# A change to a kernel

A Trainium2 kernel in Tile for eight cores. Each change is traced through the code before it is run; then its result is given, and at the end why.

## The inputs

From the reference program:

~~~python
kernel_name = 'mk_conv_preact_d1_conv_nhwc256_de0d3d'
~~~

The reference program's inputs, by name, type and shape, before any split over the cores:

~~~text
x: bfloat16 [4, 64, 64, 256]
L0_conv_coarse: bfloat16 [4, 32, 32, 256]
L0_conv_attend_w: bfloat16 [256, 256]
L0_conv_select_w: bfloat16 [256, 256]
L0_conv_offset_w: bfloat16 [512, 512]
L0_conv_om_w: bfloat16 [3, 3, 512, 216]
L0_conv_om_b: bfloat16 [216]
L0_conv_dcn_w: bfloat16 [3, 3, 256, 256]
L0_conv_dcn_b: bfloat16 [256]
~~~

## The kernel

This version passes the check below.

~~~python
from contextlib import ExitStack
import ml_dtypes
import numpy as np
import concourse.bass as bass
import concourse.tile as tile
from concourse import mybir
from concourse.libnrt import (
    PhysicalAddress,
    get_dma_mask_from_physical,
    logical_to_physical_core_id,
)
BF = mybir.dt.bfloat16
F32 = mybir.dt.float32
U16 = mybir.dt.uint16
ALU = mybir.AluOpType
ACTF = mybir.ActivationFunctionType
PSUM = bass.MemoryType.PSUM
SP = mybir.EngineType.SP
POOL = mybir.EngineType.Pool
H = W = 64
C = 256
NG, NK = 8, 9
GK = NG * NK
HALF_ROWS = 32
TROWS, TCOLS = 50, 42
REACH = 8
WROWS = 24
WIN = WROWS * TCOLS
IDX_MAX = 22 * TCOLS + 40
FCOLS = 66
FMAX = 64 * FCOLS + 64
MAGIC = 12582912.0
NBLK = 8
OMS = 216 // 8
UPC = 6 * 64 + 6 * 32
def input_shard_spec():
    b = ("core_a", "core_b")
    return {
        "x": (b, None, None, None),
        "L0_conv_coarse": (b, None, None, None),
        "L0_conv_om_w": (None, None, None, ("core_a", "core_b", "hbm")),
    }
def _consts():
    bf = ml_dtypes.bfloat16
    p = np.arange(128)
    eye = np.eye(128, dtype=np.float32)
    perm = (p[:, None] == ((p % 8) * 16 + p // 8)[None, :]).astype(np.float32)
    mats = np.concatenate([eye, -TCOLS * perm, -perm], axis=1).astype(bf)
    hx = np.zeros((32, 64), np.float32)
    for u in range(64):
        i = u // 2
        o = i - 1 if u % 2 == 0 else i + 1
        hx[i, u] += 0.75
        hx[min(max(o, 0), 31), u] += 0.25
    def up_matrix(shift, lo, hi, first):
        m = np.zeros((4, 32, 6, 64), np.float32)
        n = np.zeros((4, 32, 6, 32), np.float32)
        for j in range(6):
            u = shift + j
            if u < lo or u >= hi:
                continue
            i = u // 2
            o = i - 1 if u % 2 == 0 else i + 1
            if lo == 0:
                o = min(max(o, 0), 31)
            for row, wt in ((i, 0.75), (o, 0.25)):
                m[row - first, :, j, :] += wt * hx
                n[row - first, :, j, :] += wt * np.eye(32, dtype=np.float32)
        return np.concatenate([m.reshape(128, 384), n.reshape(128, 192)], axis=1)
    mid = up_matrix(1 + 2 * 8, -100, 200, 8)
    ups = np.zeros((2, 2, 128, UPC), np.float32)
    ups[0, 0] = up_matrix(-3, 0, 64, 0)
    ups[1, 0] = mid
    ups[0, 1] = mid
    ups[1, 1] = up_matrix(32 + 27, 0, 64, 28)
    ups = np.concatenate([np.stack([mid, mid])[:, None], ups], axis=1)
    ups = ups.transpose(0, 2, 1, 3).reshape(2, 128, 3 * UPC).astype(bf)
    tab = np.zeros((2, 128, 20), np.float32)
    for h in range(2):
        for q in range(8):
            tab[h, :, q] = 32 * h + 4 * q + p // 32 + 1
        for s in range(2):
            tab[h, :, 8 + s] = 32 * s + p % 32 + 1
        tab[h, :, 10] = h
        tab[h, :, 11] = 1 - h
        ky = np.minimum(p // 8, 8) // 3 - 1
        for blk in range(8):
            rb, s = blk // 2, blk % 2
            start = 32 * h + 8 * rb + ky - REACH
            colbase = -1 if s == 0 else 23
            tab[h, :, 12 + blk] = IDX_MAX - ((63 - start) * TCOLS + 63 - colbase)
    grp = (p[:, None] // 8 == p[None, :] // 8).astype(np.float32) / (8.0 * H * W)
    kc = np.zeros((1, 216), np.float32)
    for ch in range(144):
        k = (ch // 2) % 9
        kc[0, ch] = (k // 3 - 1) if ch % 2 == 0 else (k % 3 - 1)
    hup = np.zeros((4, 32, 3, 2, 4, 32), np.float32)
    for kx in range(3):
        for sd in range(2):
            for c in range(32):
                u = 32 * sd + c + kx - 1
                if 0 <= u < 64:
                    for r in range(4):
                        hup[r, :, kx, sd, r, c] = hx[:, u]
    pair = np.zeros((8, 128, 8), np.float32)
    for r in range(8):
        pair[r, :, r // 2 * 2 : r // 2 * 2 + 2] = 1.0
    return mats, ups, tab, grp, kc.astype(bf), pair, hup.reshape(128, 768).astype(bf)
def kernel(tc, ins, outs):
    nc = tc.nc
    V, A, P, T, S = nc.vector, nc.scalar, nc.gpsimd, nc.tensor, nc.sync
    x, coarse = ins["x"], ins["L0_conv_coarse"]
    out = outs[0]
    mats_np, ups_np, tab_np, grp_np, kc_np, pair_np, hup_np = _consts()
    mats_d = nc.inline_tensor(mats_np, name="c_mats")
    ups_d = nc.inline_tensor(ups_np, name="c_ups")
    tab_d = nc.inline_tensor(tab_np, name="c_tab")
    grp_d = nc.inline_tensor(grp_np, name="c_grp")
    pair_d = nc.inline_tensor(pair_np, name="c_pair")
    hup_d = nc.inline_tensor(hup_np, name="c_hup")
    kc_d = nc.inline_tensor(kc_np, name="c_kc")
    group = [list(range(8))]
    recv = nc.dram_tensor("recv", [4, H, W, C], BF, kind="Internal")
    recv_far = nc.dram_tensor("recv_far", [4, H, W, C], BF, kind="Internal")
    iscr = [nc.dram_tensor(f"iscr{b}", [GK, 16, 32], U16, kind="Internal") for b in range(NBLK)]
    spid = S.partition_id()
    h = S.snap(spid % 2)
    with ExitStack() as top:
        const = top.enter_context(tc.tile_pool(name="const", bufs=1))
        wk = top.enter_context(tc.tile_pool(name="wk", bufs=1))
        wp3 = top.enter_context(tc.tile_pool(name="wp3", bufs=1))
        psp = top.enter_context(tc.tile_pool(name="psp", bufs=1, space=PSUM))
        mats = const.tile([128, 384], BF, name="mats")
        ident, mrow, mcol = mats[:, 0:128], mats[:, 128:256], mats[:, 256:384]
        tab = const.tile([128, 20], F32, name="tab")
        brow = const.tile([128, 216], BF, name="brow")
        ones = const.tile([128, 128], BF, name="ones")
        dcnb = const.tile([128, 2], BF, name="dcnb")
        sel = const.tile([128, 2, C], BF, name="sel")
        tabs = [
            const.tile([128, TROWS, TCOLS, 2], BF, name="tabL"),
            const.tile([128, TROWS, TCOLS, 2], BF, name="tabR"),
        ]
        Wf = const.tile([128, 2, 8, 2 * 9 * OMS], BF, name="Wf")
        Wd = const.tile([128, 9, 2, C], BF, name="Wd")
        xs = const.tile([128, 3, 2, 2, 34, 32], BF, name="xs")
        cv = const.tile([128, 2, 34, 32], BF, name="cv")
        zs = const.tile([128, 8, 8, 3, OMS], BF, name="zs")
        hup = const.tile([128, 3, 2, 128], BF, name="hup")
        fcx = const.tile([128, 16, C], BF, name="fcx")
        small = const.tile([128, 64], F32, name="small")
        reach = const.tile([128, 2 * NBLK], F32, name="reach")
        reachs = const.tile([128, 8, 1], F32, name="reachs")
        reach1 = const.tile([128, 1], F32, name="reach1")
        far = const.tile([128, 1], BF, name="far")
        farn = const.tile([128, 1], mybir.dt.int32, name="farn")
        def bank(name="ps"):
            return psp.tile([128, 512], F32, name=name, tag="ps", bufs=3)
        def zhalf(q, half, z):
            n = 0
            for c in range(2):
                for ky in range(3):
                    l = cv[:, c, 4 * q + ky : 4 * q + ky + 4, :].rearrange("p r c -> p (r c)")
                    w0 = (c * 9 + 3 * ky) * OMS
                    T.matmul(
                        z[:, 0 : 12 * OMS],
                        l,
                        Wf[:, 1, 4 * half : 4 * half + 4, w0 : w0 + 3 * OMS],
                        start=n == 0,
                        stop=n == 5,
                    )
                    n += 1
            A.copy(zs[:, q, 4 * half : 4 * half + 4].rearrange("p r k m -> p (r k m)"), z[:, 0 : 12 * OMS])
        def zquad(q):
            for half in range(2):
                zhalf(q, half, bank("z"))
        def conv_tile(b, t, om):
            rb, s = b // 2, b % 2
            o = om[:, t, 0:216]
            T.matmul(o, ones[:], brow[:], start=True, stop=False)
            for kx in range(3):
                T.matmul(o, hup[:, kx, s, :], zs[:, 2 * rb + t, :, kx, :], start=False, stop=False)
            for kt in range(2):
                for k in range(9):
                    r = 8 * rb + 4 * t + k // 3
                    l = xs[:, k % 3, kt, s, r : r + 4, :].rearrange("p r c -> p (r c)")
                    w0 = (kt * 9 + k) * OMS
                    T.matmul(o, l, Wf[:, 0, :, w0 : w0 + OMS], start=False, stop=kt == 1 and k == 8)
        def new_om():
            return psp.tile([128, 2, 256], F32, name="om", tag="om", bufs=2)
        class Prep:
            def __init__(self, b, om, whole=None):
                self.b, self.om, self.whole = b, om, whole
            def farthest(self):
                for i in range(2):
                    past = wk.tile([128, 2, 144], BF, name="past")
                    A.activation(
                        past[:],
                        self.om[:, :, 0:144],
                        ACTF.Relu,
                        bias=small[:, 40:41],
                        scale=1.0 - 2 * i,
                        accum_out=reach[:, 2 * self.b + i : 2 * self.b + i + 1],
                    )
            def coords_u(self, t):
                b, om = self.b, self.om
                rb, s = b // 2, b % 2
                if t == 0:
                    self.u = wk.tile([128, 2, GK, 2], F32, name="u")
                uv = self.u[:].rearrange("p t (k g) y -> p t k g y", g=NG)
                q = om[:, t, 0:144].rearrange("p (g k y) -> p k g y", k=NK, y=2)
                A.activation(uv[:, t, :, :, 0], q[:, :, :, 0], ACTF.Relu, bias=tab[:, 2 * rb + t : 2 * rb + t + 1])
                A.activation(uv[:, t, :, :, 1], q[:, :, :, 1], ACTF.Relu, bias=tab[:, 8 + s : 9 + s])
            def coords_v(self):
                self.v = wk.tile([128, 2, GK, 2], F32, name="v")
                A.activation(self.v[:], self.u[:], ACTF.Relu, bias=small[:, 32:33], scale=-1.0)
                self.m = wk.tile([128, 2, GK], BF, name="m")
                A.activation(
                    self.m[:].rearrange("p t (k g) -> p t k g", g=NG),
                    self.om[:, :, 144:216].rearrange("p t (g k) -> p t k g", k=NK),
                    ACTF.Sigmoid,
                )
            def coords(self):
                self.coords_u(0)
                self.coords_u(1)
                self.coords_v()
            def round(self):
                r = wk.tile([128, 2, GK, 2], F32, name="r")
                V.tensor_scalar(r[:], self.v[:], -0.5, MAGIC, ALU.add, ALU.add)
                self.nn = wk.tile([128, 2, 2, GK], BF, name="nn")
                A.activation(
                    self.nn[:].rearrange("p t y e -> p t e y"), r[:], ACTF.Identity, bias=small[:, 33:34]
                )
            def index(self):
                b, nn, row = self.b, self.nn, mrow
                origin, top = tab[0:GK, 12 + b : 13 + b], 35
                if self.whole is not None:
                    row, origin, top = self.whole, small[0:GK, 39:40], 37
                ip = bank("ip")
                for t in range(2):
                    o = ip[0:GK, 0:256].rearrange("p (l h) -> p l h", h=16)[:, :, 8 * t : 8 * t + 8]
                    T.matmul(o, nn[:, t, 0], row, start=True, stop=False)
                    T.matmul(o, nn[:, t, 1], mcol, start=False, stop=True)
                sidx = wk.tile([GK, 16, 16], F32, name="sidx")
                A.activation(
                    sidx[:],
                    ip[0:GK, 0:256].rearrange("p (l h) -> p l h", h=16),
                    ACTF.Relu,
                    bias=origin,
                    scale=-1.0,
                )
                self.ixt = wk.tile([GK, 16, 2, 16], U16, name="ixt")
                for y in range(2):
                    A.activation(
                        self.ixt[:, :, y], sidx[:], ACTF.Relu, bias=small[0:GK, top + y : top + y + 1], scale=-1.0
                    )
            def index_store(self):
                S.dma_start(out=iscr[self.b][:], in_=self.ixt[:].rearrange("e l y i -> e l (y i)"))
            def index_direct(self, lo, hi):
                if lo == 0:
                    self.ix = wk.tile([128, NK, 32], U16, name="ix", bufs=2)
                for k in range(lo, hi):
                    S.dma_start(
                        out=self.ix[:, k, :], in_=self.ixt[NG * k : NG * k + NG].rearrange("g l y i -> g l (y i)")
                    )
            def index_load(self):
                b = self.b
                self.ix = wk.tile([128, NK, 32], U16, name="ix", bufs=2)
                S.dma_start(out=self.ix[:], in_=iscr[b][:].rearrange("(k g) l i -> (g l) k i", g=NG))
            def frac(self):
                self.fr = wk.tile([128, 2, 2, GK], BF, name="fr")
                nv = self.nn[:].rearrange("p t y e -> p t e y")
                V.tensor_tensor(self.fr[:].rearrange("p t y e -> p t e y"), self.v[:], nv, ALU.subtract)
            def wy0(self):
                self.wy = wk.tile([128, 2, 2, GK], BF, name="wy")
                V.tensor_tensor(self.wy[:, :, 0], self.m[:], self.fr[:, :, 0], ALU.mult)
            def wy1(self):
                V.tensor_tensor(self.wy[:, :, 1], self.m[:], self.wy[:, :, 0], ALU.subtract)
            def w40(self):
                self.w4 = wk.tile([128, 2, 2, 2, GK], BF, name="w4")
                fx = self.fr[:, :, 1].unsqueeze(2).broadcast_to([128, 2, 2, GK])
                V.tensor_tensor(self.w4[:, :, 0], self.wy[:], fx, ALU.mult)
            def w41(self):
                V.tensor_tensor(self.w4[:, :, 1], self.wy[:], self.w4[:, :, 0], ALU.subtract)
            def weights(self):
                self.frac()
                self.wy0()
                self.wy1()
                self.w40()
                self.w41()
            def weights_t(self, both=False):
                self.wT = wk.tile([GK, 2, 512, 2], BF, name="wT", bufs=2)
                for y in range(2):
                    wp = bank("wp")
                    for xx in range(2):
                        for t in range(2):
                            o = wp[0:GK].rearrange("p (n x) -> p n x", x=2)[:, 128 * t : 128 * t + 128, xx]
                            T.matmul(o, self.w4[:, t, xx, y], ident, start=True, stop=True)
                    (V.tensor_copy if both and y else A.copy)(
                        self.wT[:, y], wp[0:GK].unsqueeze(2).broadcast_to([GK, 512, 2])
                    )
        def load_x(b):
            for t in range(2):
                r = 8 * (b // 2) + 4 * t
                S.dma_start(
                    out=fcx[:, 2 * b + t, :],
                    in_=x[0, bass.ds(h * 32 + r, 4), 32 * (b % 2) : 32 * (b % 2) + 32, :],
                )
        preps = {}
        w3s = {}
        def load_w(j, q=S):
            b, k3 = j // 3, j % 3
            if b >= NBLK:
                return
            w3 = w3s[j] = wp3.tile([128, 3, 2048], BF, name="w3", bufs=3)
            wT = preps[b].wT
            for kk in range(3):
                k = 3 * k3 + kk
                q.dma_start(
                    out=w3[:, kk],
                    in_=wT[NG * k : NG * k + NG]
                    .rearrange("g y n d -> g (y n d)")
                    .unsqueeze(1)
                    .broadcast_to([NG, 16, 2048]),
                )
        with ExitStack() as st:
            sp = st.enter_context(tc.tile_pool(name="start", bufs=1))
            attw = sp.tile([128, 2, C], BF, name="attw")
            offx = sp.tile([128, 2, 512], BF, name="offx")
            offc = sp.tile([128, 2, 512], BF, name="offc")
            omw = sp.tile([128, 9, 4 * OMS], BF, name="omw")
            wmine = sp.tile([128, 2, 2 * 9 * OMS], BF, name="wmine")
            selT = sp.tile([128, 2, C], BF, name="selT")
            grp = sp.tile([128, 128], F32, name="grp")
            mfb = sp.tile([128, 2], BF, name="mfb")
            part = sp.tile([128, 4], F32, name="part")
            parts = sp.tile([128, 8, 4], F32, name="parts")
            picked = sp.tile([128, 4, 8], F32, name="picked")
            pair = sp.tile([128, 8], F32, name="pair")
            xo = sp.tile([128, 16, 258], BF, name="xo")
            xh = sp.tile([128, C], BF, name="xh")
            sp.tile([128, 1312], BF, name="pad")
            xT = sp.tile([128, 2, 34, W], BF, name="xT")
            dg = sp.tile([128, 2, 128], F32, name="dg")
            AT = sp.tile([128, 4, 512], BF, name="AT")
            cg = sp.tile([128, 9, C], BF, name="cg")
            sp.tile([128, 1500], BF, name="pad2")
            ups = sp.tile([128, 3, UPC], BF, name="ups")
            manual = tc.manual_schedule(
                engines={mybir.EngineType.PE, mybir.EngineType.DVE, SP, mybir.EngineType.Activation, POOL}
            )
            st.enter_context(manual)
            V.memset(ones[:], 1.0)
            V.memset(brow[:], 0.0)
            V.memset(small[:, 32:33], 65.0)
            V.memset(small[:, 33:34], -MAGIC)
            V.memset(small[:, 40:41], 1.0 - REACH)
            V.memset(small[:, 22:24], -0.5)
            V.memset(small[:, 35:36], float(IDX_MAX))
            V.memset(small[:, 36:37], float(IDX_MAX + TCOLS))
            V.memset(xo[:, :, 0:1], 1.0)
            V.memset(xo[:, :, 257:258], 1.0)
            P.memset(xs[:, 0, :, 0, :, 0:1], 0.0)
            P.memset(xs[:, 2, :, 1, :, 31:32], 0.0)
            P.memset(tabs[0][:, :, 0, :], 0.0)
            P.memset(tabs[1][:, :, 41, :], 0.0)
            offw = ins["L0_conv_offset_w"]
            base = [(11, 0), (14, 0), (16, 1), (16, 4), (16, 7), (16, 10), (15, 13), (12, 16), (9, 19)]
            def load_coarse(g):
                mul, off = base[g]
                S.dma_start(
                    out=cgt(g),
                    in_=coarse[0, bass.ds(h * mul + off, 4), :, :].rearrange("r w c -> (r w) c"),
                )
            def cgt(g):
                return late[:, g - 3, :] if g in (3, 4) else cg[:, g, :]
            def load_ups(v):
                S.dma_start(
                    out=ups[:, v],
                    in_=ups_d[bass.ds(h, 1), :, v * UPC : v * UPC + UPC].rearrange("o p n -> (o p) n"),
                )
            S.dma_start(out=sel[:], in_=ins["L0_conv_select_w"].rearrange("(t p) f -> p t f", p=128))
            A.dma_start(out=mats[:], in_=mats_d[:, :])
            S.dma_start(out=offx[:], in_=offw[0:256, :].rearrange("(t p) f -> p t f", p=128))
            A.dma_start(out=omw[:], in_=ins["L0_conv_om_w"].rearrange("a b (p m) f -> p (a b) (m f)", m=4))
            S.dma_start(out=offc[:], in_=offw[256:512, :].rearrange("(p t) f -> p t f", t=2))
            S.dma_start(out=xh[:], in_=x[0, 31:33, :, :].rearrange("r w c -> (r w) c"))
            xown = x[0, bass.ds(h * 32, 32), :, :].rearrange("(i r) w c -> (r w) i c", r=2)
            for j in range(2):
                S.dma_start(out=xo[:, 8 * j : 8 * j + 8, 1:257], in_=xown[:, 8 * j : 8 * j + 8, :])
            A.activation(small[:, 34:35], small[:, 32:33], ACTF.Sigmoid)
            load_coarse(1)
            load_ups(1)
            load_coarse(2)
            load_ups(0)
            S.dma_start(out=tab[:], in_=tab_d[bass.ds(h, 1), :, :].rearrange("o p c -> (o p) c"))
            S.dma_start(out=pair[:], in_=pair_d[bass.ds(spid, 1), :, :].rearrange("o p c -> (o p) c"))
            load_coarse(0)
            S.dma_start(out=grp[:], in_=grp_d[:, :])
            S.dma_start(out=attw[:], in_=ins["L0_conv_attend_w"].rearrange("(t p) f -> p t f", p=128))
            S.dma_start(out=brow[0:1, :], in_=ins["L0_conv_om_b"][:].unsqueeze(0))
            S.dma_start(out=brow[1:2, :], in_=kc_d[:, :])
            S.dma_start(out=hup[:], in_=hup_d[:, :].rearrange("p (k s c) -> p k s c", k=3, s=2))
            S.dma_start(out=dcnb[:], in_=ins["L0_conv_dcn_b"].rearrange("(h p) -> p h", p=128))
            for f in range(2):
                ps = bank()
                for c in range(2):
                    T.matmul(ps[:, c * 128 : c * 128 + 128], sel[:, c, f * 128 : f * 128 + 128], ident, start=True, stop=True)
                V.tensor_copy(selT[:, f, :], ps[:, 0:256])
            for m in range(4):
                ps = bank()
                for f in range(2):
                    T.matmul(ps[:, 0:256], offx[:, f, m:512:4], selT[:, f, :], start=f == 0, stop=f == 1)
                (A.copy if m % 2 else V.tensor_copy)(AT[:, m, 0:256], ps[:, 0:256])
            with tc.collective(replica_groups=group, shared_outs=[Wf[:], parts[:]], sems=3) as wcc:
                for half in range(2):
                    if half == 1:
                        for m in range(4):
                            ps = bank()
                            for c in range(2):
                                T.matmul(
                                    ps[:, c * 128 : c * 128 + 128], offc[:, c, m:512:4], ident, start=True, stop=True
                                )
                            if m % 2:
                                A.mul(AT[:, m, 256:512], ps[:, 0:256], 2.0)
                            else:
                                V.tensor_scalar(AT[:, m, 256:512], ps[:, 0:256], 2.0, None, ALU.mult)
                    for c in range(2):
                        kt = 2 * half + c
                        ps = bank()
                        for m in range(4):
                            T.matmul(
                                ps[:, 0 : 9 * OMS],
                                AT[:, m, kt * 128 : kt * 128 + 128],
                                omw[:, :, m * OMS : m * OMS + OMS],
                                start=m == 0,
                                stop=m == 3,
                            )
                        (A.copy if c else V.tensor_copy)(
                            wmine[:, half, c * 9 * OMS : (c + 1) * 9 * OMS], ps[:, 0 : 9 * OMS]
                        )
                    wcc.remote_dma_broadcast_einops(
                        Wf[:, half], wmine[:, half], remote_sem=wcc.sems[half], repeat="R p f -> S p R f"
                    )
                def table(g, later=None):
                    v = {1: 1, 6: 2}.get(g, 0)
                    nr = 6 if g < 8 else 2
                    r0 = 6 * g
                    msk = tab[:, 10:11] if g == 0 else tab[:, 11:12] if g >= 7 else None
                    for c in range(2):
                        ps = bank()
                        T.matmul(ps[:, 0 : nr * 64], cgt(g)[:, c:C:2], ups[:, v, 0 : nr * 64], start=True, stop=True)
                        psv = ps[:, 0 : nr * 64].rearrange("p (r w) -> p r w", w=W)
                        o = tabs[0][:, r0 : r0 + nr, 1:42, c]
                        i = psv[:, :, 0:41]
                        if msk is None:
                            A.copy(o, i)
                        else:
                            A.activation(o, i, ACTF.Copy, scale=msk)
                        if later is None:
                            right(r0, nr, c, psv, msk)
                        else:
                            later.append((r0, nr, c, psv, msk))
                def right(r0, nr, c, psv, msk):
                    o = tabs[1][:, r0 : r0 + nr, 0:41, c]
                    i = psv[:, :, 23:64]
                    if msk is None:
                        V.tensor_copy(o, i)
                    else:
                        V.tensor_scalar(o, i, msk, None, ALU.mult)
                def vertical(g):
                    v = {1: 1, 6: 2}.get(g, 0)
                    r0 = 6 * g - 8
                    lo = max(-r0, 0)
                    ps = bank()
                    for c in range(2):
                        T.matmul(ps[:, 192 * c : 192 * c + 192], cgt(g)[:, c:C:2], ups[:, v, 384:UPC], start=True, stop=True)
                    A.copy(
                        cv[:, :, r0 + lo : r0 + 6, :],
                        ps[:, 0:384].rearrange("p (t r w) -> p t r w", t=2, w=32)[:, :, lo:6, :],
                    )
                gram = [psp.tile([128, 512], F32, name=f"gram{c}", tag="dp", bufs=2) for c in range(2)]
                def stats(t, i, first, last):
                    T.matmul(gram[0][:, 0:129], t[:, i, 1:129], t[:, i, 0:129], start=first, stop=last)
                    T.matmul(gram[1][:, 0:129], t[:, i, 129:257], t[:, i, 129:258], start=first, stop=last)
                ps = bank()
                for c in range(2):
                    T.matmul(ps[:, c * 128 : c * 128 + 128], xh[:, c * 128 : c * 128 + 128], ident, start=True, stop=True)
                for c in range(2):
                    V.tensor_copy(
                        xT[:, c, 0:34:33, :], ps[:, c * 128 : c * 128 + 128].rearrange("p (r w) -> p r w", w=W)
                    )
                for i2 in range(8):
                    ps = bank()
                    for q in range(2):
                        i = 2 * i2 + q
                        stats(xo, i, i == 0, i == 15)
                        for c in range(2):
                            T.matmul(
                                ps[:, c * 256 + q * 128 : c * 256 + q * 128 + 128],
                                xo[:, i, 1 + c * 128 : 129 + c * 128],
                                ident,
                                start=True,
                                stop=True,
                            )
                    for c in range(2):
                        (A.copy if c else V.tensor_copy)(
                            xT[:, c, 4 * i2 + 1 : 4 * i2 + 5, :],
                            ps[:, c * 256 : c * 256 + 256].rearrange("p (r w) -> p r w", w=W),
                        )
                for c in range(2):
                    d = 1 - c
                    V.tensor_tensor(dg[:, c], gram[c][:, d : d + 128], ident, ALU.mult)
                    A.copy(part[:, c : c + 1], gram[c][:, 128 * c : 128 * c + 1])
                for c in range(2):
                    V.tensor_reduce(part[:, 2 + c : 3 + c], dg[:, c], axis=mybir.AxisListType.X, op=ALU.add)
                wcc.remote_dma_broadcast_einops(parts[:], part[:], remote_sem=wcc.sems[2], repeat="R p f -> S p R f")
                vertical(1)
                vertical(2)
                dg2 = sp.tile([128, 2, 128], F32, name="dg")
                late = dg2[:].rearrange("p a b -> p (a b)").bitcast(BF).rearrange("p (g c) -> p g c", g=2)
                for g in (3, 4, 5):
                    load_coarse(g)
                load_ups(2)
                for g in (6, 7, 8):
                    load_coarse(g)
                for m in range(3):
                    S.dma_start(
                        out=Wd[:, 3 * m : 3 * m + 3],
                        in_=ins["L0_conv_dcn_w"][m].rearrange("k (p t) f -> p k t f", t=2),
                    )
            for half in (1, 0):
                wcc.wait_inc(wcc.sems[half], 16, acquire=[Wf[:, half]])
            wcc.wait_inc(wcc.sems[2], 16, acquire=[parts[:]])
            table(0)
            tr = []
            table(1, tr)
            zb = [psp.tile([128, 512], F32, name=f"z{n}", tag="dp", bufs=2) for n in range(2)]
            zb += [new_om().rearrange("p t c -> p (t c)") for n in range(2)]
            zhalf(0, 0, zb[0])
            V.tensor_tensor(
                picked[:],
                parts[:].rearrange("p r v -> p v r"),
                pair[:].unsqueeze(1).broadcast_to([128, 4, 8]),
                ALU.mult,
            )
            V.tensor_reduce(small[:, 0:4], picked[:], axis=mybir.AxisListType.X, op=ALU.add)
            pst = psp.tile([128, 2, C], F32, name="pst", tag="f", bufs=1).rearrange("p t c -> p (t c)")
            T.matmul(pst[:, 0:4], grp[:], small[:, 0:4], start=True, stop=True)
            mg, ex2 = small[:, 4:6], small[:, 6:8]
            zhalf(0, 1, zb[1])
            zhalf(1, 0, zb[2])
            V.tensor_copy(small[:, 4:8], pst[:, 0:4])
            var, rstd, mf, sg = small[:, 8:10], small[:, 10:12], small[:, 12:14], small[:, 14:16]
            sc, nb = small[:, 16:18], small[:, 18:20]
            V.tensor_tensor(var, mg, mg, ALU.mult)
            V.tensor_tensor(var, ex2, var, ALU.subtract)
            V.tensor_scalar(var, var, 1e-5, None, ALU.add)
            P.tensor_tensor(rstd, var, small[:, 22:24], ALU.pow)
            V.scalar_tensor_tensor(mf, small[:, 0:2], 1.0 / (H * W), mg, ALU.mult, ALU.subtract)
            V.tensor_tensor(mfb[:], mf, rstd, ALU.mult)
            for o in range(2):
                for c in range(2):
                    T.matmul(pst[:, 4 + o : 5 + o], attw[:, c, o * 128 : o * 128 + 128], mfb[:, c : c + 1], start=c == 0, stop=c == 1)
            zhalf(1, 1, zb[3])
            om0, om1 = new_om(), new_om()
            p0, p1 = preps[0], preps[1] = Prep(0, om0), Prep(1, om1)
            A.activation(sg, pst[:, 4:6], ACTF.Sigmoid)
            V.scalar_tensor_tensor(sc, sg, 1.0, rstd, ALU.add, ALU.mult)
            V.scalar_tensor_tensor(nb, mg, -1.0, sc, ALU.mult, ALU.mult)
            def normalized(s, c, lo, hi, eng):
                for kx in (1, 0, 2):
                    a = 32 * s + kx - 1
                    a0, a1 = max(a, 0), min(a + 32, 64)
                    o = xs[:, kx, c, s, lo:hi, a0 - a : a1 - a]
                    i = xT[:, c, lo:hi, a0:a1]
                    if eng is A:
                        A.activation(o, i, ACTF.Identity, bias=nb[:, c : c + 1], scale=sc[:, c : c + 1])
                    else:
                        eng.tensor_scalar(o, i, sc[:, c : c + 1], nb[:, c : c + 1], ALU.mult, ALU.add)
                if lo == 0 or hi == 34:
                    row, msk = (0, 10) if lo == 0 else (33, 11)
                    hv = xs[:, :, c, s, row, :]
                    if eng is A:
                        A.mul(hv, hv, tab[:, msk : msk + 1])
                    else:
                        eng.tensor_scalar(hv, hv, tab[:, msk : msk + 1], None, ALU.mult)
            normalized(0, 0, 0, 6, V)
            normalized(0, 1, 0, 6, A)
            normalized(1, 1, 0, 10, P)
            normalized(0, 0, 6, 10, V)
            normalized(0, 1, 6, 10, A)
            normalized(0, 1, 10, 34, P)
            normalized(1, 1, 10, 34, P)
            conv_tile(0, 0, om0)
            normalized(1, 0, 0, 10, V)
            for r in tr:
                right(*r)
            table(2)
            conv_tile(0, 1, om0)
            normalized(0, 0, 10, 34, V)
            p0.coords()
            table(3)
            p0.round()
            conv_tile(1, 0, om1)
            table(4)
            p0.index()
            p0.index_direct(0, 3)
            p0.weights()
            p0.weights_t(True)
            load_w(0, A)
            p0.index_direct(3, 9)
            load_w(1)
            load_w(2)
            table(5)
            table(6)
            table(7)
            table(8)
            normalized(1, 0, 10, 34, V)
            p0.farthest()
            conv_tile(1, 1, om1)
            for g in (3, 4, 5, 6):
                vertical(g)
            V.tensor_copy(small[:, 24:26], dcnb[:])
            p1.coords()
            p1.farthest()
            zquad(2)
        with ExitStack() as st:
            gp = st.enter_context(tc.tile_pool(name="gp", bufs=1, reuse_waits="tile"))
            depth = 3
            def gather(b, k3, whole=None):
                rb, s = b // 2, b % 2
                g3 = gp.tile([128, 3, 2048], BF, name="g3", bufs=depth)
                for kk in range(3):
                    k = 3 * k3 + kk
                    if whole is None:
                        r0 = (8 * rb + k // 3) * TCOLS
                        words = tabs[s][:].rearrange("p r c e -> p (r c e)").bitcast(F32)[:, r0 : r0 + WIN]
                    else:
                        words = whole[:].rearrange("p r c e -> p (r c e)").bitcast(F32)
                    P.indirect_copy(
                        g3[:, kk].bitcast(F32).rearrange("p (n e) -> p n e", e=2),
                        words.rearrange("p (n e) -> p n e", e=2),
                        preps[b].ix[:, k, :],
                        True,
                    )
                return g3
            def blend_taps(g3, w3):
                s3 = gp.tile([128, 3, 1024], BF, name="s3", bufs=depth)
                for kk in range(3):
                    V.tensor_tensor(g3[:, kk], g3[:, kk], w3[:, kk], ALU.mult)
                    V.tensor_tensor(s3[:, kk], g3[:, kk, 0:1024], g3[:, kk, 1024:2048], ALU.add)
                return s3
            def blend(g3, w3, xsum, between=None, between2=None):
                V.tensor_tensor(g3[:], g3[:], w3[:], ALU.mult)
                if between:
                    between()
                s3 = gp.tile([128, 3, 1024], BF, name="s3", bufs=depth)
                if xsum:
                    V.tensor_tensor(g3[:, :, 0:1024], g3[:, :, 0:1024], g3[:, :, 1024:2048], ALU.add)
                    if between2:
                        between2()
                    gv = g3[:, :, 0:1024].rearrange("p k (n x e) -> p k n x e", x=2, e=2)
                    o = s3[:, :, 0:512].rearrange("p k (n e) -> p k n e", e=2)
                    V.tensor_tensor(o, gv[:, :, :, 0], gv[:, :, :, 1], ALU.add)
                else:
                    V.tensor_tensor(s3[:], g3[:, :, 0:1024], g3[:, :, 1024:2048], ALU.add)
                return s3
            def dcn(dp, s3, k3, xsum):
                n = 1 if xsum else 2
                for kk in range(3):
                    for e in range(2):
                        for half in range(2):
                            for xx in range(n):
                                T.matmul(
                                    dp[:, half, :],
                                    Wd[:, 3 * k3 + kk, e, half * 128 : half * 128 + 128],
                                    s3[:, kk, 2 * xx + e : 512 * n : 2 * n],
                                    start=(k3 + kk + e + half + xx == 0),
                                    stop=(k3 == 2 and kk == 2 and e == 1 and half == 1 and xx == n - 1),
                                )
            def relu(dp):
                rr = wk.tile([128, 2, C], BF, name="rr", bufs=2)
                for half in range(2):
                    A.activation(rr[:, half], dp[:, half], ACTF.Relu, bias=small[:, 24 + half : 25 + half])
                return rr
            def base(b):
                rb, s = b // 2, b % 2
                f = psp.tile([128, 2, C], F32, name="f", tag="f", bufs=1)
                for t in range(2):
                    r = 8 * rb + 4 * t + 1
                    for c in range(2):
                        l = xs[:, 1, c, s, r : r + 4, :].rearrange("p r c -> p (r c)")
                        T.matmul(f[:, t], l, sel[:, c, :], start=t + c == 0, stop=False)
                    T.matmul(f[:, t], ident, fcx[:, 2 * b + t, :], start=False, stop=False)
                return f
            def finish(b, f, rr):
                for t in range(2):
                    for half in range(2):
                        T.matmul(
                            f[:, t, half * 128 : half * 128 + 128],
                            rr[:, half, 128 * t : 128 * t + 128],
                            ident,
                            start=False,
                            stop=t + half == 2,
                        )
                A.copy(fcx[:, 2 * b : 2 * b + 2], f[:])
            def rect(dram, bi, h0, b):
                rb, s = b // 2, b % 2
                return dram[
                    bi, 32 * h0 + 8 * rb : 32 * h0 + 8 * rb + 8, 32 * s : 32 * s + 32, :
                ].rearrange("(t r) w c -> r w t c", t=2)
            def rows_of(dram, b):
                rb, s = b // 2, b % 2
                return dram[:].rearrange("b (h r) w c -> (b h) r w c", h=2)[1:8, 8 * rb : 8 * rb + 8, 32 * s : 32 * s + 32, :]
            def send(cc, j, blocks, late=(), recv=recv):
                for arm in tc.SwitchCoreId([POOL], n=128):
                    me = arm.logical % 8
                    root = arm.logical - me
                    if me == 0:
                        if j == 0:
                            cc.wait_entry_barrier(synchronizes=[recv[:]])
                        total = sum(
                            bin(get_dma_mask_from_physical(logical_to_physical_core_id(root + q), arm.pa.phys)).count("1")
                            for q in range(1, 8)
                        )
                        if blocks:
                            cc.wait_inc(cc.sems[j], total * len(blocks), acquire=[rows_of(recv, b) for b in blocks])
                        for b in late:
                            P.dma_start(out=rows_of(out, b), in_=rows_of(recv, b))
                        continue
                    phys = logical_to_physical_core_id(root)
                    pa = PhysicalAddress.from_phys(phys)
                    mask = get_dma_mask_from_physical(arm.pa.phys, phys)
                    for b in blocks:
                        cc.remote_dma(
                            rect(recv, me // 2, me % 2, b),
                            fcx[:, 2 * b : 2 * b + 2, :],
                            remote_sem=cc.sems[j],
                            pid=pa.pnc,
                            routing_id=pa.rid,
                            dma_engine_mask=mask,
                        )
                for b in blocks:
                    for t in range(2):
                        r = 8 * (b // 2) + 4 * t
                        S.dma_start(out=out[0, r : r + 4, 32 * (b % 2) : 32 * (b % 2) + 32, :], in_=fcx[:, 2 * b + t, :])
            sends = {b: ([b - 1], [b - 2] if b > 1 else []) for b in range(1, 7)}
            sends[7] = ([6], [5, 6])
            engines = {mybir.EngineType.PE, mybir.EngineType.DVE, SP, mybir.EngineType.Activation, POOL}
            with tc.collective(replica_groups=group, shared_outs=[recv[:], reachs[:]], sems=9) as cc:
                with tc.manual_schedule(engines=engines):
                    om = new_om()
                    conv_tile(2, 0, om)
                    zquad(3)
                    last = None
                    load_x(0)
                    nsent = 0
                    for b in range(NBLK):
                        dp = psp.tile([128, 2, C], F32, name="dp", tag="dp", bufs=2)
                        nxt = None
                        prv = preps.get(b + 1)
                        xsum = (False, b < NBLK - 2, False)
                        if b + 2 < NBLK:
                            conv_tile(b + 2, 1, om)
                            nxt = preps[b + 2] = Prep(b + 2, om)
                            if b:
                                nxt.coords()
                        g3 = gather(b, 0)
                        if b == 0:
                            s3 = blend_taps(g3, w3s[0])
                            p1.round()
                            p1.index()
                            p1.index_store()
                            p1.index_load()
                            p1.frac()
                            p1.wy0()
                            p1.wy1()
                            p1.w40()
                            nxt.coords()
                        else:
                            s3 = blend(g3, w3s[3 * b], xsum[0], prv.w40 if prv else None)
                        if b + 1 < NBLK:
                            load_x(b + 1)
                        if prv:
                            prv.w41()
                        if last:
                            finish(*last)
                        if prv:
                            prv.weights_t()
                        load_w(3 * b + 3)
                        dcn(dp, s3, 0, xsum[0])
                        if nxt:
                            nxt.farthest()
                        g3 = gather(b, 1)
                        s3 = blend(g3, w3s[3 * b + 1], xsum[1], None, nxt.round if nxt else None)
                        load_w(3 * b + 4)
                        dcn(dp, s3, 1, xsum[1])
                        if b + 4 < 8:
                            zquad(b + 4)
                        if nxt:
                            nxt.index()
                            nxt.index_store()
                        if b + 3 < NBLK:
                            om = new_om()
                            conv_tile(b + 3, 0, om)
                        f = base(b)
                        g3 = gather(b, 2)
                        if b in sends:
                            send(cc, nsent, *sends[b])
                            nsent += 1
                        if b == 6:
                            V.tensor_reduce(reach1[:], reach[:], axis=mybir.AxisListType.X, op=ALU.max)
                            cc.remote_dma_broadcast_einops(
                                reachs[:], reach1[:], remote_sem=cc.sems[8], repeat="R p f -> S p R f"
                            )
                        if b == NBLK - 1:
                            s3 = blend_taps(g3, w3s[3 * b + 2])
                        else:
                            s3 = blend(g3, w3s[3 * b + 2], xsum[2], nxt.frac if nxt else None)
                        load_w(3 * b + 5)
                        if nxt:
                            nxt.index_load()
                            nxt.wy0()
                            nxt.wy1()
                        dcn(dp, s3, 2, xsum[2])
                        last = (b, f, relu(dp))
                    finish(*last)
                    send(cc, nsent, [7], [7])
                    cc.wait_inc(cc.sems[8], 16, acquire=[reachs[:]])
                    V.tensor_reduce(reach1[:], reachs[:].rearrange("p r o -> p (r o)"), axis=mybir.AxisListType.X, op=ALU.max)
                    V.tensor_scalar(far[:], reach1[:], 0.0, None, ALU.is_gt)
                    ps = bank()
                    T.matmul(ps[:, 0:1], ones[:], far[:], start=True, stop=True)
                    A.copy(farn[:], ps[:, 0:1])
        with ExitStack() as st:
            gp = st.enter_context(tc.tile_pool(name="far", bufs=1))
            depth = 1
            anyfar = nc.values_load(farn[0:1, 0:1], min_val=0, max_val=128)
            with tc.If(anyfar > 0):
                rowf = gp.tile([128, 128], BF, name="rowf")
                tabw = gp.tile([128, FCOLS, FCOLS, 2], BF, name="tabw")
                cgw = gp.tile([128, 12, C], BF, name="cgw")
                upw = gp.tile([128, 3, 384], BF, name="upw")
                V.tensor_scalar(rowf[:], mrow, FCOLS / TCOLS, None, ALU.mult)
                V.memset(small[:, 39:40], 0.0)
                V.memset(small[:, 37:38], float(FMAX))
                V.memset(small[:, 38:39], float(FMAX + FCOLS))
                V.memset(tabw[:, :, 0:66:65, :], 0.0)
                for v, hh in ((0, 0), (1, 0), (2, 1)):
                    S.dma_start(out=upw[:, v], in_=ups_d[hh, :, v * UPC : v * UPC + 384])
                firsts = [0] + list(range(1, 29, 3)) + [28]
                for g, f0 in enumerate(firsts):
                    S.dma_start(out=cgw[:, g], in_=coarse[0, f0 : f0 + 4, :, :].rearrange("r w c -> (r w) c"))
                    v = {0: 1, 11: 2}.get(g, 0)
                    j0, j1, r0 = {0: (2, 6, 0), 11: (4, 6, 64)}.get(g, (0, 6, 2 * f0 + 2))
                    for c in range(2):
                        ps = bank()
                        T.matmul(ps[:, 0:384], cgw[:, g, c:C:2], upw[:, v], start=True, stop=True)
                        V.tensor_copy(
                            tabw[:, r0 : r0 + j1 - j0, 1:65, c],
                            ps[:, 64 * j0 : 64 * j1].rearrange("p (r w) -> p r w", w=W),
                        )
                for b in range(NBLK):
                    om = new_om()
                    conv_tile(b, 0, om)
                    conv_tile(b, 1, om)
                    p = preps[b] = Prep(b, om, rowf[:])
                    p.coords()
                    p.round()
                    p.index()
                    p.index_store()
                    p.index_load()
                    p.weights()
                    p.weights_t()
                    load_x(b)
                    f = base(b)
                    dp = psp.tile([128, 2, C], F32, name="dp", tag="dp", bufs=2)
                    for k3 in range(3):
                        load_w(3 * b + k3)
                        dcn(dp, blend(gather(b, k3, tabw), w3s[3 * b + k3], False), k3, False)
                    finish(b, f, relu(dp))
                with tc.collective(replica_groups=group, shared_outs=[recv_far[:]], sems=1) as cc:
                    send(cc, 0, list(range(NBLK)), list(range(NBLK)), recv_far)
~~~

## The check

Each version is built for the chip and then run in the instruction-level simulator with its race detector on. The run must end, and the outputs must be finite and agree with the reference within bounds. A version can fail by a data race, a semaphore race, a deadlock, NaN or inf, wrong values, a read of memory that it has not written, or a refusal by the build. The simulator fills memory that was never written with NaN and refuses most reads of bytes that still belong to an earlier tile. Tile gives a tile its slot at its first write; tiles of one tag take their slots in the order in which the code first writes them, while other ready work may be reordered; a deadlock over slots is found when the kernel is built. The race detector takes semaphore waits and drains, with what follows from them, as order. Queue order serves between TensorE's matmuls and transposes, except in the row-tile case below; on another engine it does not order a compute instruction's write after an earlier compute instruction's read, whatever the distance. It also counts as data races, when nothing orders them, two engines on one PSUM bank and 32-partition quadrant, reads included; two matmuls from different row tiles of one tiling mode into one bank and quadrant; and two Pool instructions in which different Q7 cores both read or both write the same 16 partitions, the cores being counted from each operand's start partition. A wait on an engine's compute instruction covers its earlier compute instructions. Most reads of SBUF or PSUM bytes last written under another tensor's name are refused, padding included.

## Change 1, to the kernel above

~~~diff
--- before.py
+++ after.py
@@ -256,17 +256,18 @@
                     )
             def index_store(self):
                 S.dma_start(out=iscr[self.b][:], in_=self.ixt[:].rearrange("e l y i -> e l (y i)"))
-            def index_direct(self, lo, hi):
+            def index_direct(self, n):
+                self.ix = wk.tile([128, NK, 32], U16, name="ix", bufs=2)
+                for k in range(n):
+                    S.dma_start(
+                        out=self.ix[:, k, :], in_=self.ixt[NG * k : NG * k + NG].rearrange("g l y i -> g l (y i)")
+                    )
+            def index_load(self, lo=0):
                 if lo == 0:
                     self.ix = wk.tile([128, NK, 32], U16, name="ix", bufs=2)
-                for k in range(lo, hi):
-                    S.dma_start(
-                        out=self.ix[:, k, :], in_=self.ixt[NG * k : NG * k + NG].rearrange("g l y i -> g l (y i)")
-                    )
-            def index_load(self):
-                b = self.b
-                self.ix = wk.tile([128, NK, 32], U16, name="ix", bufs=2)
-                S.dma_start(out=self.ix[:], in_=iscr[b][:].rearrange("(k g) l i -> (g l) k i", g=NG))
+                S.dma_start(
+                    out=self.ix[:, lo:], in_=iscr[self.b][NG * lo :].rearrange("(k g) l i -> (g l) k i", g=NG)
+                )
             def frac(self):
                 self.fr = wk.tile([128, 2, 2, GK], BF, name="fr")
                 nv = self.nn[:].rearrange("p t y e -> p t e y")
@@ -308,7 +309,7 @@
                 )
         preps = {}
         w3s = {}
-        def load_w(j, q=S):
+        def load_w(j):
             b, k3 = j // 3, j % 3
             if b >= NBLK:
                 return
@@ -316,7 +317,7 @@
             wT = preps[b].wT
             for kk in range(3):
                 k = 3 * k3 + kk
-                q.dma_start(
+                S.dma_start(
                     out=w3[:, kk],
                     in_=wT[NG * k : NG * k + NG]
                     .rearrange("g y n d -> g (y n d)")
@@ -339,12 +340,12 @@
             pair = sp.tile([128, 8], F32, name="pair")
             xo = sp.tile([128, 16, 258], BF, name="xo")
             xh = sp.tile([128, C], BF, name="xh")
-            sp.tile([128, 1312], BF, name="pad")
+            sp.tile([128, 2480], BF, name="pad")
             xT = sp.tile([128, 2, 34, W], BF, name="xT")
             dg = sp.tile([128, 2, 128], F32, name="dg")
             AT = sp.tile([128, 4, 512], BF, name="AT")
+            sp.tile([128, 2304], BF, name="pad2")
             cg = sp.tile([128, 9, C], BF, name="cg")
-            sp.tile([128, 1500], BF, name="pad2")
             ups = sp.tile([128, 3, UPC], BF, name="ups")
             manual = tc.manual_schedule(
                 engines={mybir.EngineType.PE, mybir.EngineType.DVE, SP, mybir.EngineType.Activation, POOL}
@@ -562,10 +563,10 @@
             for o in range(2):
                 for c in range(2):
                     T.matmul(pst[:, 4 + o : 5 + o], attw[:, c, o * 128 : o * 128 + 128], mfb[:, c : c + 1], start=c == 0, stop=c == 1)
+            A.activation(sg, pst[:, 4:6], ACTF.Sigmoid)
             zhalf(1, 1, zb[3])
             om0, om1 = new_om(), new_om()
             p0, p1 = preps[0], preps[1] = Prep(0, om0), Prep(1, om1)
-            A.activation(sg, pst[:, 4:6], ACTF.Sigmoid)
             V.scalar_tensor_tensor(sc, sg, 1.0, rstd, ALU.add, ALU.mult)
             V.scalar_tensor_tensor(nb, mg, -1.0, sc, ALU.mult, ALU.mult)
             def normalized(s, c, lo, hi, eng):
@@ -605,11 +606,12 @@
             conv_tile(1, 0, om1)
             table(4)
             p0.index()
-            p0.index_direct(0, 3)
+            p0.index_direct(3)
+            p0.index_store()
             p0.weights()
             p0.weights_t(True)
-            load_w(0, A)
-            p0.index_direct(3, 9)
+            load_w(0)
+            p0.index_load(3)
             load_w(1)
             load_w(2)
             table(5)
@@ -645,11 +647,13 @@
                         True,
                     )
                 return g3
-            def blend_taps(g3, w3):
+            def blend_taps(g3, w3, between=None):
                 s3 = gp.tile([128, 3, 1024], BF, name="s3", bufs=depth)
                 for kk in range(3):
                     V.tensor_tensor(g3[:, kk], g3[:, kk], w3[:, kk], ALU.mult)
                     V.tensor_tensor(s3[:, kk], g3[:, kk, 0:1024], g3[:, kk, 1024:2048], ALU.add)
+                    if kk == 1 and between:
+                        between()
                 return s3
             def blend(g3, w3, xsum, between=None, between2=None):
                 V.tensor_tensor(g3[:], g3[:], w3[:], ALU.mult)
@@ -752,7 +756,6 @@
                 with tc.manual_schedule(engines=engines):
                     om = new_om()
                     conv_tile(2, 0, om)
-                    zquad(3)
                     last = None
                     load_x(0)
                     nsent = 0
@@ -768,8 +771,7 @@
                                 nxt.coords()
                         g3 = gather(b, 0)
                         if b == 0:
-                            s3 = blend_taps(g3, w3s[0])
-                            p1.round()
+                            s3 = blend_taps(g3, w3s[0], p1.round)
                             p1.index()
                             p1.index_store()
                             p1.index_load()
@@ -778,6 +780,7 @@
                             p1.wy1()
                             p1.w40()
                             nxt.coords()
+                            zquad(3)
                         else:
                             s3 = blend(g3, w3s[3 * b], xsum[0], prv.w40 if prv else None)
                         if b + 1 < NBLK:
~~~

### Trace

1. The diff, hunk by hunk.
 - `index_direct(n)` allocates `ix` and copies only the first n taps from `ixt`. `index_load(lo=0)` reads `iscr[b][NG*lo:]` into `ix[:, lo:]` and allocates only when lo is 0.
 - `load_w` loses its queue argument; all its DMAs go to the S queue.
 - The start pool's `pad` goes from 1312 to 2480 bf16 and `pad2` from 1500 to 2304; `pad2` moves before `cg`.
 - The Sigmoid into `sg` moves ahead of `zhalf(1, 1, zb[3])`.
 - Block 0's index path becomes three direct DMAs, `index_store`, `load_w(0)` and `index_load(3)`.
 - `blend_taps` takes `between`, called after tap 1.
 - `zquad(3)` leaves the place after `conv_tile(2, 0, om)`.
 - In trip b=0, `p1.round` is passed as `between`.
 - `zquad(3)` now stands after `nxt.coords()` in trip b=0.

2. Index path: do the shapes agree? `iscr[0]` is [72,16,32]. With lo=3 the slice starts at row 24 and leaves 48 rows, so `(k g)` with g=8 gives k=6. The destination `ix[:, 3:]` is [128,6,32]. Source element (g,l,k,i) is row 24+8k+g, which is `ixt` row 8(k+3)+g, the row tap k+3 needs. The pair (g,l) has strides 512 and 32 with 16 values of l, so it merges to 128 rows. `index_direct(3)` covers taps 0, 1 and 2. No tap is missing, and `self.ix` exists before the load because `index_direct` made it.

3. Does the load come after the store? Both are on S, and the Trainium skill (DMA page) says that two DMAs through the same engine are not ordered and that the completion semaphore is the order. Both name `iscr[0]`, so Tile has a read-after-write dependency and makes the wait. The store waits for `ixt`, written by ACT from `for y in range(2):`. No later S instruction is needed by either. The next writer of `ixt`, `p1.index()`, gets a dependency on the three direct DMAs and the store. The path closes.

4. `load_w(0)` on S: could it block? S runs the direct DMAs, the store, then three w3 DMAs waiting for `wT`. `wT` comes from `A.copy` and `V.tensor_copy` of `wp`, which need `w4` and the PE, none of which waits for an S instruction queued behind `load_w(0)`. The first three `w3` slots are fresh (`bufs=3`). There is no cycle.

5. Space. Const tiles, rounded to 32 bytes: mats 768, tab 96, brow 448, ones 256, dcnb 32, sel 1024, tabs 16832, Wf 15552, Wd 9216, xs 26112, cv 4352, zs 10368, hup 1536, fcx 8192, small 256, the five reach/far tiles 192: 95232. The wk pool: 20640 (wT 8192, rr 2048, ix 1152, the rest 9248). w3: 36864. Together 152736. Of about 208 KiB this leaves about 60,000. The start pool without pads is 41568; pads of 4960 and 4608 make 51136. The later gp pool is 3×12288 + 3×6144 = 55296, larger still and unchanged. Space closes.

6. Does the new layout put live start tiles under gp slots wrongly? xT now lies at 24640..33344, under g3 slot 2 (24576..36864), and cg at 43072..47680, under s3 slot 1. `reuse_waits="tile"` still makes each new tile wait for the old tiles it covers. Their readers, `normalized` and `table`/`vertical`, are all queued before the gp block. That closes without a cycle.

7. `sg` moved: the writer of `pst[:, 4:6]` is the `attw` matmul loop, still above it. On ACT the order is now `zhalf(1,0)` copy, `sg`, `zhalf(1,1)` copy. `mfb` comes from V and P, which do not need `zb[3]`'s copy. The PE's next matmuls go to `zb[3]`, another bank than `pst`. `om0` and `om1` reuse the om slots of `zb[2]` and `zb[3]`, whose copies are both queued on ACT before `conv_tile(0, 0, om0)`'s output is read. That closes.

8. `between` in `blend_taps`: at kk=1 `p1.round` issues one V `tensor_scalar` reading `v` and one ACT activation writing `nn`. `v` was written by `p1.coords()` before the gp block. `p1.index()` follows later, so `nn` is made before it is read. At b=7 the default None skips it. That closes.

9. `zquad(3)`: who reads `zs[:, 3]` first? `zquad(q)` calls `zhalf`, whose last line is `A.copy(zs[:, q, 4 * half : 4 * half + 4]...`. It is the only writer of `zs`. Calls before the gp block: `zhalf` for q=0 and 1, then `zquad(2)`. So rows 0 to 2 exist on entry. The reader is `T.matmul(o, hup[:, kx, s, :], zs[:, 2 * rb + t, :, kx, :], ...)` with rb = b//2.
 - Before the loop, `conv_tile(2, 0, om)`: rb=1, t=0, row 2. Written.
 - Trip b=0, at its top: `conv_tile(b + 2, 1, om)` is `conv_tile(2, 1, om)`: rb=1, t=1, row 3.

10. Is row 3 written by then? In the changed trip b=0 the order is `conv_tile(2, 1, om)`, `preps[2]`, `gather(0, 0)`, `blend_taps`, the p1 steps, `nxt.coords()`, and only then `zquad(3)`. The block is under `manual_schedule` with PE and ACT listed, and dependencies follow the order in which the code writes accesses. The matmul is therefore traced before any write of row 3, and the later copy becomes a write after that read, so it waits for the read. The three matmuls with kx=0..2 of that conv read 8×27 values per kx, all 648 values of row 3 per partition, never written.

11. Could an earlier tile or a memset fill row 3? `zs` is in the const pool with bufs=1, and the memsets on V and P name `ones`, `brow`, `small`, `xo`, `xs` and `tabs`, not `zs`. The bytes are fresh and hold the simulator's NaN fill. The weights in `hup` have zeros, but a zero times NaN stays NaN, so om of block 2 could not be finite even if the run went on.

12. Other rows: `conv_tile(3, 0)` in b=0 reads row 2; b=1 runs `conv_tile(3, 1)` on row 3, after `zquad(3)`; b=0's `zquad(4)` precedes b=1's `conv_tile(4, 0)`; `zquad(5)` in b=1 precedes b=2's `conv_tile(4, 1)`. Only block 2's second tile is affected. The bank tag for `zquad(3)` rotates through three `ps` slots without any cycle visible.

13. Forecast. The index, queue, pad and Sigmoid changes all close. The certain fault, on every schedule, is the PE reading `zs[:, 3]` in `conv_tile(2, 1, om)` before `zquad(3)` writes it. The read of never-written memory is met first; NaN in om and later in the coordinates would be its consequence, so E is the near alternative to G.

Verdict before the run: it reads memory that it has not written, or goes out of bounds (chance of passing: 3 in 100).

### Result

The version read memory that it had not written, or went out of bounds.

~~~text
concourse.bass_interp.WorkerFailure: Worker process crashed during simulation: 1 (exit code 1), 2 (exit code 1), 3 (exit code 1), 4 (exit code 1), 5 (exit code 1), 6 (exit code 1), 7 (exit code 1), 8 (exit code 1)
Worker 1 raised RuntimeError: Attempt to read data for sbuf tensor zs_120 (id: 18) accessed memory that's uninitialized
(The other workers' errors are in this exception's `raised`, and on stderr.)
~~~

## Trying a fix

Steps 9 and 10 found it: `zs_120` in the message is `zs`, read in row 3 by `conv_tile(2, 1, om)`. Postponing that conv behind the moved `zquad(3)` supplies the row and keeps the move; `nxt.coords()` must then follow the conv.

~~~diff
--- before.py
+++ after.py
@@ -766,7 +766,7 @@
                         xsum = (False, b < NBLK - 2, False)
                         if b + 2 < NBLK:
-                            conv_tile(b + 2, 1, om)
                             nxt = preps[b + 2] = Prep(b + 2, om)
                             if b:
+                                conv_tile(b + 2, 1, om)
                                 nxt.coords()
                         g3 = gather(b, 0)
@@ -780,6 +780,7 @@
                             p1.wy1()
                             p1.w40()
+                            zquad(3)
+                            conv_tile(2, 1, om)
                             nxt.coords()
-                            zquad(3)
                         else:
                             s3 = blend(g3, w3s[3 * b], xsum[0], prv.w40 if prv else None)
~~~

Row 3 is now written by both `zhalf` copies before its first reader, and `nxt.coords()` reads a finished `om`. No tile is added; `om` is rebound only later in the trip. On the PE the conv waits for ACT copies that wait for nothing behind it. Later trips keep their order. The remaining risk is a fault in the pads, index path or `between` that the crash hid; those hunks trace clean. Chance of passing: 88 in 100.

The patched version passed the check.

The run confirms that row 3 is now written before its first reader, and no fault hidden by the crash showed; it was not run on a chip. The patch cures the fault and keeps the moved `zquad(3)`. It gives up the conv's place ahead of block 0's gather and first blend; calling `zquad(3)` right after `zquad(2)` would keep that place but give up the move (not run). The pads, `between` and index hunks were tested only together.

## Why change 1 failed

The rule is that SBUF must be written before a plain matmul reads it; the check lists a read of memory not written among the failures, and the message applies it. The code supplies the order: a dependency follows the order in which accesses are written, so a read that stands before its only writer gets no wait for it. Before the change, `zquad(3)` between `conv_tile(2, 0, om)` and the loop protected this read.

On a chip the matmuls would add whatever those bytes held into block 2's offsets and masks, so harm follows (not run).

The trace in hindsight. Steps 9 and 10 decided it, and they hold. The result settles the choice that step 13 left open: a refused read rather than a NaN further on.

A detail of step 11 is false. It says the memsets "name `ones`, `brow`, `small`, `xo`, `xs` and `tabs`"; the far branch also has `V.memset(tabw[:, :, 0:66:65, :], 0.0)`. It does not touch `zs`, so the conclusion stands.

The sums in step 5 (95232, 20640, 36864, 41568, 51136, 55296) recount right. The offsets in step 6 assume that tiles are laid out in declaration order, which no printed line states. The patched version passes with the same pads, but that does not prove those offsets.

To carry over. When a call that fills one row of a persistent tile is moved inside a loop, list that row's readers by index in the first trip, and check that the write stands before the first of them in code order.
